# A change to a kernel

A Trainium2 kernel in Tile for eight cores. Each change is traced through the code before it is run; then its result is given, and at the end why.

## The inputs

From the reference program:

~~~python
kernel_name = 'mk_conv_attn_hybrid_d2_conv_nchw256_r2_1ec99b'
~~~

The reference program's inputs, by name, type and shape, before any split over the cores:

~~~text
x: bfloat16 [32, 128, 32, 32]
L0_conv_Wq: bfloat16 [128, 128]
L0_conv_bq: bfloat16 [128]
L0_conv_Wk: bfloat16 [128, 128]
L0_conv_bk: bfloat16 [128]
L0_conv_Wv: bfloat16 [128, 128]
L0_conv_bv: bfloat16 [128]
L1_attn_in_proj_w: bfloat16 [2, 512, 128]
L1_attn_conv_w: bfloat16 [2, 256, 4]
L1_attn_conv_b: bfloat16 [2, 256]
L1_attn_x_proj_w: bfloat16 [2, 48, 256]
L1_attn_dt_proj_w: bfloat16 [2, 256, 16]
L1_attn_dt_proj_b: bfloat16 [2, 256]
L1_attn_A_log: bfloat16 [2, 256, 16]
L1_attn_Dp: bfloat16 [2, 256]
L1_attn_out_proj_w: bfloat16 [2, 128, 256]
L1_attn_ln_g: bfloat16 [128]
L1_attn_ln_b: bfloat16 [128]
L1_attn_w1: bfloat16 [256, 128]
L1_attn_b1: bfloat16 [256]
L1_attn_w2: bfloat16 [128, 256]
L1_attn_b2: bfloat16 [128]
L1_ffn_attention_mask: bfloat16 [8, 1, 1, 2048]
L1_ffn_wr: bfloat16 [128, 1]
L1_ffn_br: bfloat16 [1]
L1_ffn_w1: bfloat16 [128, 512]
L1_ffn_b1: bfloat16 [512]
L1_ffn_w2: bfloat16 [512, 128]
L1_ffn_b2: bfloat16 [128]
~~~

## The kernel

This version passes the check below. Parts that the changes do not touch are left out, as marked.

~~~python
import numpy as np
import concourse.bass as bass
from concourse import mybir
from concourse.kernels.custom_comms.mesh import tile_mesh_allgather_device
F32 = mybir.dt.float32
BF = mybir.dt.bfloat16
ALU = mybir.AluOpType
AF = mybir.ActivationFunctionType
AX = mybir.AxisListType
GROUPS = [list(range(8))]
NB = 4
L = 1024
DS = 16
KK = 511
NDG = 2
# ... lines 16 to 18 left out
def kernel(tc, ins, outs):
    nc = tc.nc
    V, S, G, SY = nc.vector, nc.scalar, nc.gpsimd, nc.sync
    PSUM = bass.MemoryType.PSUM
    out = outs[0]
    import contextlib
    with contextlib.ExitStack() as es:
        cp = es.enter_context(tc.tile_pool(name="const", bufs=1))
        bp = es.enter_context(tc.tile_pool(name="batch", bufs=2))
        wp = es.enter_context(tc.tile_pool(name="work", bufs=1))
        po = es.enter_context(tc.tile_pool(name="po", bufs=2, space=PSUM))
        early = tc.tile_pool(name="early", bufs=1, space=PSUM)
        pe_ = early.__enter__()
        cur = {"pool": pe_, "tag": "w", "bufs": 2}
        def use(pool, tag, bufs):
            cur.update(pool=pool, tag=tag, bufs=bufs)
        def o_f():
            return cur["pool"].tile([128, 512], F32, name="o", tag=cur["tag"], bufs=cur["bufs"])
        def o_b():
            return cur["pool"].tile([128, 8, 128], BF, name="ob", tag=cur["tag"], bufs=cur["bufs"])
        BASE = "natural_log_exp_and_others"
        S.preload_act_table_set(BASE)
        act = S.activation
        cols = {"n": 0.0}
        raw_matmul, raw_transpose = nc.tensor.matmul, nc.tensor.transpose
        class PEng:
            def matmul(self, out, lhsT, rhs, **k):
                cols["n"] += out.free_size() * lhsT.shape[0] / 128.0
                return raw_matmul(out, lhsT=lhsT, rhs=rhs, **k)
            def transpose(self, out, a, b):
                cols["n"] += out.shape[-1]
                return raw_transpose(out, a, b)
        T = PEng()
        def cpy(dst, src):
            return act(dst, src, AF.Copy)
        def load_x(b):
            xb = wp.tile([128, L], BF, name="xb")
            SY.dma_start(out=xb[:], in_=ins["x"][b].rearrange("c h w -> c (h w)"))
            return xb
        xb0 = load_x(0)
        rr = {"n": 0}
        def dma(out, in_):
            rr["n"] += 1
            (SY if rr["n"] % 2 else S).dma_start(out=out, in_=in_)
        eye = np.eye(128, dtype=np.float32)
        tab = nc.inline_tensor(
            np.concatenate([eye, eye - 1.0 / 128.0, np.full((128, 128), 1.0 / 128.0, np.float32), np.ones((128, 128), np.float32)], axis=1),
            name="tab_mats",
        )
        mats = cp.tile([128, 4, 128], BF, name="mats")
        G.dma_start(out=mats[:].rearrange("p a b -> p (a b)"), in_=tab[:, :])
        zeros = cp.tile([128, 128], BF, name="zeros")
        V.memset(zeros[:], 0.0)
        zero = zeros[:]
        ident, cent, avg, ones = (mats[:, i, :] for i in range(4))
        def col(name, ap, k, eng=None):
            raw = cp.tile([128, k], BF, name=name + "_r")
            dma(raw[:], ap)
            t = cp.tile([128, k], F32, name=name)
            V.tensor_copy(t[:], raw[:])
            return t
        def colv(name, vec, k):
            return col(name, vec.rearrange("(k p) -> p k", p=128), k)
        def nat(name, ap, shape, tag=None):
            t = wp.tile(shape, BF, name=name, tag=tag) if tag else cp.tile(shape, BF, name=name)
            dma(t[:], ap)
            return t
        def transposed(dst, srcs, eng=None):
            i = 0
            while i < len(srcs):
                n = min(8, len(srcs) - i)
                o = o_b()
                for k in range(n):
                    rows = srcs[i + k].shape[0]
                    cols = srcs[i + k].shape[1]
                    T.transpose(o[:cols, k, :rows], srcs[i + k], ident[:rows, :rows])
                cpy(dst[:, i:i + n, :], o[:dst.shape[0], :n, :dst.shape[2]])
                i += n
        cdd = [nc.dram_tensor(f"cdd{i}", [16, 1024], BF) for i in range(4)]
        gin = [nc.dram_tensor(f"gin{i}", [128, 1024], BF) for i in range(NB)]
        gout = [nc.dram_tensor(f"gout{i}", [8, 128, 1024], BF) for i in range(NB)]
        wqkv_n = wp.tile([128, 3, 128], BF, name="wqkv_n", tag="hs", bufs=4)
        for i, k in enumerate(("Wq", "Wk", "Wv")):
            dma(wqkv_n[:, i, :], ins["L0_conv_" + k][:, :])
        wqkv = cp.tile([128, 3, 128], BF, name="wqkv")
        transposed(wqkv, [wqkv_n[:, i, :] for i in range(3)])
        bq = colv("bq", ins["L0_conv_bq"][:], 1)
        bk = colv("bk", ins["L0_conv_bk"][:], 1)
        bv = colv("bv", ins["L0_conv_bv"][:], 1)
        bqs = cp.tile([128, 1], F32, name="bqs")
        SC = float(128 ** -0.5)
# ... lines 110 to 219 stand in the diff
        def layernorm(src, emit):
            for h in range(2):
                c = o_f()
                T.matmul(c[:], lhsT=centf[:] if src.dtype == F32 else cent, rhs=src[:, H[h]], start=True, stop=True)
                sq = wp.tile([128, 512], BF, name="sq")
                act(sq[:], c[:], AF.Square)
                yield
                v = o_f()
                T.matmul(v[:], lhsT=avg, rhs=sq[:], start=True, stop=True)
                lv = wp.tile([128, 512], F32, name="lv")
                act(lv[:], v[:], AF.Ln, bias=eps[:, 0:1])
                rs = wp.tile([128, 512], F32, name="rstd")
                act(rs[:], lv[:], AF.Exp, scale=-0.5)
                emit(h, c, rs)
                yield
        def attn(b):
            d = st[b] = {k: {} for k in ("xc", "sz", "dt", "uT", "dg", "yg")}
            xb = xb0 if b == 0 else load_x(b)
            yield
            q = wp.tile([128, L], BF, name="q", tag="s0")
            k = wp.tile([128, L], BF, name="k", tag="s1")
            for i, (dst, bias, sc) in enumerate(((q, bqs, SC), (k, bk, 1.0))):
                for h in range(2):
                    o = o_f()
                    T.matmul(o[:], lhsT=wqkv[:, i, :], rhs=xb[:, H[h]], start=True, stop=True)
                    act(dst[:, H[h]], o[:], AF.Identity, bias=bias[:, 0:1], scale=sc)
                yield
            vT = wp.tile([128, 8, 128], BF, name="vT", tag="s2")
            for h in range(2):
                o = o_f()
                for j in range(4):
                    m = h * 4 + j
                    T.matmul(o[:, j * 128:(j + 1) * 128], lhsT=xb[:, m * 128:(m + 1) * 128], rhs=wqkv[:, 2, :], start=True, stop=True)
                cpy(vT[:, h * 4:h * 4 + 4, :], o[:].rearrange("p (a c) -> p a c", a=4))
            yield
            t0 = bp.tile([128, L], F32, name="t0")
            d["t0"] = t0
            ET = {}
            def finish(nh):
                ob = o_f()
                for m in range(8):
                    T.matmul(ob[:], lhsT=ones, rhs=ET[nh][:, m, :], start=(m == 0), stop=(m == 7))
                rb = wp.tile([128, 512], F32, name="rb", tag="rstd")
                act(rb[:], ob[:], AF.Ln)
                act(rb[:], rb[:], AF.Exp, scale=-1.0)
                yield
                oa = o_f()
                for m in range(8):
                    T.matmul(oa[:], lhsT=vT[:, m, :], rhs=ET[nh][:, m, :], start=(m == 0), stop=(m == 7))
                av = wp.tile([128, 512], F32, name="av", tag="lv")
                V.tensor_tensor(av[:], oa[:], rb[:], op=ALU.mult)
                V.scalar_tensor_tensor(t0[:, H[nh]], av[:], bv[:, 0:1], xb[:, H[nh]], op0=ALU.add, op1=ALU.add)
                yield
            nd = wp.tile([128, 8, 128], BF, name="nd")
            def maxima(nb):
                mx2 = wp.tile([128, 2], F32, name="mx2", bufs=2)
                for h in range(2):
                    o = o_f()
                    T.matmul(o[:], lhsT=q[:, nb * 128:(nb + 1) * 128], rhs=k[:, H[h]], start=True, stop=True)
                    V.reduce_max(mx2[:, h:h + 1], o[:], axis=AX.X)
                nm = wp.tile([128, 1], F32, name="nm", bufs=2)
                V.tensor_reduce(nm[:], mx2[:], op=ALU.max, axis=AX.X, negate=True)
                V.tensor_scalar(nd[:, nb, :], ident, nm[:, 0:1], None, op0=ALU.mult)
            for nb in range(4):
                maxima(nb)
                yield
            for nh in range(2):
                ET[nh] = wp.tile([128, 8, 512], BF, name="ET", tag="et")
                for m in range(8):
                    o = o_f()
                    T.matmul(o[:], lhsT=k[:, m * 128:(m + 1) * 128], rhs=q[:, H[nh]], start=True, stop=False)
                    T.matmul(o[:], lhsT=ones, rhs=nd[:, nh * 4:nh * 4 + 4, :].rearrange("p a c -> p (a c)"), start=False, stop=True)
                    act(ET[nh][:, m, :], o[:], AF.Exp)
                    if m % 2:
                        if nh == 0:
                            maxima(4 + m // 2)
                        yield
                yield from finish(nh)
        def pre0(b):
            d = st[b]
            xp = d["xp"] = [wp.tile([128, L + 4], BF, name=f"xp{r}", tag=f"s{r}") for r in range(2)]
            for r in range(2):
                V.memset(xp[r][:, 0:4], 0.0)
            def emit(h, c, rs):
                V.tensor_tensor(xp[0][:, 4 + h * 512:4 + (h + 1) * 512], c[:], rs[:], op=ALU.mult)
# ... lines 305 to 310 stand in the diff
            pa = bp.tile([128, 4, L], BF, name="pa", bufs=2)
            for t in range(2):
                i = r * 2 + t
                d["xc"][i], d["sz"][i] = pa[:, t, :], pa[:, 2 + t, :]
                for h in range(2):
                    o = o_f()
                    for k in range(4):
                        s0 = 1 + k + h * 512
# ... lines 319 to 337 stand in the diff
            o = o_f()
            for j in range(8):
                for hh in range(2):
                    for t in range(2):
# ... lines 342 to 357 stand in the diff
                d["dt"][i] = dt[:, t, :]
                for h in range(2):
                    o = o_f()
                    T.matmul(o[:], lhsT=dtw[:, i, :], rhs=xd[:16, H[h]], start=True, stop=True)
                    act(dt[:, t, H[h]], o[:], AF.Softplus, bias=dtb[:, i:i + 1])
            S.preload_act_table_set(BASE)
            yield 2
            uu = []
            for t in range(2):
                u = wp.tile([128, L], BF, name="u", tag="s5" if t == 0 else "s0")
                uu.append(u)
                V.tensor_tensor(
                    u[:].rearrange("p (j h q) -> p h j q", h=2, j=8),
                    dt[:, t, :].rearrange("p (h j q) -> p h j q", h=2, j=8),
                    pa[:, t, :].rearrange("p (h j q) -> p h j q", h=2, j=8),
                    op=ALU.mult,
                )
            yield
            for t in range(2):
                o = o_b()
                for j in range(8):
                    T.transpose(o[:, j, :], uu[t][:, j * 128:(j + 1) * 128], ident)
                uT = bp.tile([128, 8, 128], BF, name="uT", bufs=4)
                cpy(uT[:], o[:])
                d["uT"][2 * r + t] = uT
                yield
        U = [(b, i, s) for b in range(NB) for i in range(4) for s in range(DS)]
        TOT = len(U)
        cbs, at, bt_, hs_, hc_, yt = {}, {}, {}, {}, {}, {}
        def load_c(n):
            b, i, s = U[n]
            cbs[n // 4] = wp.tile([128, 4, L], BF, name="cb", bufs=2)
            SY.dma_start(out=cbs[n // 4][:], in_=cdd[(b * 2 + i // 2) % 4][s:s + 4, :].partition_broadcast(128))
        def decay(n):
            b, i, s = U[n]
            at[n] = wp.tile([128, L], F32, name="a", bufs=6)
            act(at[n][:], st[b]["dt"][i], AF.Exp, scale=aneg[:, i, s:s + 1])
        def inject(n):
            b, i, s = U[n]
            dg, uT = st[b]["dg"][i // 2], st[b]["uT"][i]
            bt_[n] = pb.tile([128, L], F32, name="bps")
            for j in range(8):
                for h in range(2):
                    c0 = h * 512 + j * 64
                    T.matmul(bt_[n][:, c0:c0 + 64], lhsT=uT[h * 64:h * 64 + 64, j, :], rhs=dg[h * 64:h * 64 + 64, j, :, s], start=True, stop=True)
        def scan(n):
            hs_[n] = wp.tile([128, L], BF, name="hs", bufs=4)
            V.tensor_tensor_scan(hs_[n][:], at.pop(n)[:], bt_.pop(n)[:], 0.0, ALU.mult, ALU.add)
        def weigh(n):
            hc_[n] = wp.tile([128, L], BF, name="hc", bufs=4)
            G.tensor_tensor(hc_[n][:], hs_.pop(n)[:], cbs[n // 4][:, n % 4, :], op=ALU.mult)
        def collect(n):
            b, i, s = U[n]
            d = st[b]
            if s == 0:
                yt[0] = py.tile([128, L], F32, name="y")
                for h in range(2):
                    T.matmul(yt[0][:, H[h]], lhsT=ddp[:, i, :], rhs=d["xc"][i][:, H[h]], start=True, stop=False)
            hc = hc_.pop(n)
            for h in range(2):
                T.matmul(yt[0][:, H[h]], lhsT=ident, rhs=hc[:, H[h]], start=False, stop=(s == DS - 1))
            if s == DS - 1:
                yg = wp.tile([128, L], BF, name=f"yg{i}")
                V.tensor_tensor(yg[:], yt[0][:], d["sz"][i], op=ALU.mult)
                d["yg"][i] = yg
        def keep_warm(want):
            while cols["n"] < want:
                T.matmul(yt[0][:, 0:512], lhsT=zero, rhs=mats[:].rearrange("p a b -> p (a b)"), start=False, stop=False)
        def post_m(b):
            d = st[b]
            m = wp.tile([128, L], BF, name="m", tag="m")
            d["m"] = m
# ... lines 430 to 436 stand in the diff
            d = st[b]
            m = d["m"]
            hn = wp.tile([128, L], BF, name="hn", tag="s0")
            def emit(h, c, rs):
                V.tensor_tensor(hn[:, H[h]], c[:], rs[:], op=ALU.mult)
            yield from layernorm(m, emit)
            hid = [wp.tile([128, L], BF, name=f"hid{k}", tag=("s2", "s5")[k]) for k in range(2)]
# ... lines 444 to 461 stand in the diff
            def emit2(h, c, rs):
                V.tensor_tensor(x2f[:, H[h]], c[:], rs[:], op=ALU.mult)
                G.tensor_copy(x2[:, H[h]], x2f[:, H[h]])
# ... lines 465 to 484 stand in the diff
            G.tensor_tensor(base[:], t1[:], x2f[:], op=ALU.add)
            d["sel"] = (wi, rank, base, x2)
            yield
        def postB(b):
            while fill:
                fill.pop(0)()
            wi, rank, base, x2 = st[b]["sel"]
            fh = wp.tile([128, 4, L], BF, name="fh", tag="et")
# ... lines 493 to 507 stand in the diff
            yield 1
            swb = wp.tile([128, L], BF, name="swb", tag="E")
            for h in range(2):
                o = o_f()
                T.matmul(o[:], lhsT=ones, rhs=swd[:, h * 4:h * 4 + 4, :].rearrange("p a c -> p (a c)"), start=True, stop=True)
                cpy(swb[:, H[h]], o[:])
            yield
            res = wp.tile([128, L], BF, name="res", tag="m")
# ... lines 516 to 524 stand in the diff
            yield
            tile_mesh_allgather_device(tc, gout[b][:, :, :], gin[b][:, :], replica_groups=GROUPS)
            def store():
                for r in range(8):
                    SY.dma_start(out=out[r * NB + b].rearrange("c h w -> c (h w)"), in_=gout[b][r])
            later.append(store)
            yield
        def step(g, *where):
            if where:
                use(*where)
            v = next(g, "end")
            rest["n"] = v if isinstance(v, int) else 0
            rest["hold"] = v == "hold"
# ... lines 538 to 549 stand in the diff
        early.__exit__(None, None, None)
        pb = es.enter_context(tc.tile_pool(name="pb", bufs=2, space=PSUM, reuse_waits="tile"))
        py = es.enter_context(tc.tile_pool(name="py", bufs=1, space=PSUM, reuse_waits="tile"))
        use(po, "o", 2)
        def side(b):
            j = []
# ... lines 556 to 575 stand in the diff
            jobs = []
            for b in range(NB):
                jobs += side(b)
                credit, hold, late_n = 0.0, 0, None
# ... lines 580 to 586 stand in the diff
                            advance(jobs)
                    if not rest["hold"]:
                        for _ in range(2 if n else AHEAD):
                            if made < min(n + AHEAD, TOT - 1) + 1:
                                decay(made)
                                made += 1
                    assert made > n
                    if n + 1 < TOT:
                        inject(n + 1)
                    scan(n)
                    weigh(n)
                    if n % 4 == 0 and n + 4 < TOT:
                        load_c(n + 4)
                    if n >= LATE:
                        collect(n - LATE)
                    credit = min(credit + RATES[b], 3.0)
                    while jobs and credit >= 1.0 and n >= max(jobs[0][0], hold):
                        credit -= 1.0
                        advance(jobs)
                        hold = n + rest["n"]
                    if fill and n % 64 > 3:
                        fill.pop(0)()
                    if later:
                        late_n = late_n or n + 10
                        if n == late_n:
                            later.pop()()
                            late_n = None
                    if n >= LATE and U[n - LATE][2] < DS - 1:
                        keep_warm(2500)
            while jobs:
                if not step(jobs[0][1]):
                    jobs.pop(0)
            while later:
                later.pop()()
            for n in range(TOT - LATE, TOT):
                collect(n)
        with tc.manual_schedule(engines={mybir.EngineType.Activation}):
            for g in (post_m(NB - 1), post(NB - 1), postB(NB - 1)):
                while step(g):
                    pass
            later.pop()()
~~~

## The check

Each version is built for the chip and then run in the instruction-level simulator with its race detector on. The run must end, and the outputs must be finite and agree with the reference within bounds. A version can fail by a data race, a semaphore race, a deadlock, NaN or inf, wrong values, a read of memory that it has not written, or a refusal by the build. The simulator fills memory that was never written with NaN and refuses most reads of bytes that still belong to an earlier tile. Tile gives a tile its slot at its first write; tiles of one tag take their slots in the order in which the code first writes them, while other ready work may be reordered; a deadlock over slots is found when the kernel is built. The race detector takes semaphore waits and drains, with what follows from them, as order. Queue order serves between TensorE's matmuls and transposes, except in the row-tile case below; on another engine it does not order a compute instruction's write after an earlier compute instruction's read, whatever the distance. It also counts as data races, when nothing orders them, two engines on one PSUM bank and 32-partition quadrant, reads included; two matmuls from different row tiles of one tiling mode into one bank and quadrant; and two Pool instructions in which different Q7 cores both read or both write the same 16 partitions, the cores being counted from each operand's start partition. A wait on an engine's compute instruction covers its earlier compute instructions. Most reads of SBUF or PSUM bytes last written under another tensor's name are refused, padding included.

## Change 1, to the kernel above

~~~diff
--- before.py
+++ after.py
@@ -110,110 +110,120 @@
         V.tensor_scalar(bqs[:], bq[:], SC, None, op0=ALU.mult)
         eps = cp.tile([128, 1], F32, name="eps")
         V.memset(eps[:], 1e-5)
-        aneg = b1f = b2f = br = centf = convb = convw = cw = ddp = dgd = dpc = dtb = dtw = f1 = f2 = fb1 = fb2 = identf = lng = negtri = ow = w1g = w2s = wlin = wrb = wrf = xpw = zw = None
-        def prepare():
-            nonlocal aneg, b1f, b2f, br, centf, convb, convw, cw, ddp, dgd, dpc, dtb, dtw, f1, f2, fb1, fb2, identf, lng, negtri, ow, w1g, w2s, wlin, wrb, wrf, xpw, zw
-            centf = cp.tile([128, 128], F32, name="centf")
-            dma(out=centf[:], in_=tab[:, 128:256])
-            identf = cp.tile([128, 128], F32, name="identf")
-            dma(out=identf[:], in_=tab[:, 0:128])
-            convw = cp.tile([128, 4, 4], F32, name="convw")
-            cwr = cp.tile([128, 4, 4], BF, name="cwr")
-            for r in range(2):
-                dma(out=cwr[:, 2 * r:2 * r + 2, :], in_=ins["L1_attn_conv_w"][r].rearrange("(k p) c -> p k c", p=128))
-            V.tensor_copy(convw[:], cwr[:])
-            inp_n = nat("inp_n", ins["L1_attn_in_proj_w"][:, :, :].rearrange("r (k p) c -> p (r k) c", p=128), [128, 8, 128], tag="yg0")
-            cws = wp.tile([128, 16, 128], BF, name="cws", tag="cb", bufs=2)
-            for r in range(2):
-                for t in range(2):
-                    for k in range(4):
-                        G.tensor_scalar(cws[:, (r * 2 + t) * 4 + k, :], inp_n[:, r * 4 + t, :], convw[:, r * 2 + t, k:k + 1], None, op0=ALU.mult)
-            cw = cp.tile([128, 16, 128], BF, name="cw")
-            transposed(cw, [cws[:, i, :] for i in range(16)])
-            zw = cp.tile([128, 4, 128], BF, name="zw")
-            transposed(zw, [inp_n[:, r * 4 + 2 + t, :] for r in range(2) for t in range(2)])
-            xp_n = nat("xp_n", ins["L1_attn_x_proj_w"][:, :, :].rearrange("r e d -> e r d"), [48, 2, 256], tag="yg1")
-            xpw = cp.tile([128, 4, 48], BF, name="xpw")
+        W = {}
+        def w(name, shape, dt=BF):
+            W[name] = cp.tile(shape, dt, name=name)
+            return W[name]
+        def scaled(dst, r):
+            for t in range(2):
+                for k in range(4):
+                    G.tensor_scalar(dst[:, t * 4 + k, :], inp_n[:, r * 4 + t, :], convw[:, r * 2 + t, k:k + 1], None, op0=ALU.mult)
+        inp_n = nat("inp_n", ins["L1_attn_in_proj_w"][:, :, :].rearrange("r (k p) c -> p (r k) c", p=128), [128, 8, 128], tag="x2f")
+        cwr = cp.tile([128, 4, 4], BF, name="cwr")
+        for r in range(2):
+            dma(out=cwr[:, 2 * r:2 * r + 2, :], in_=ins["L1_attn_conv_w"][r].rearrange("(k p) c -> p k c", p=128))
+        xp_n = nat("xp_n", ins["L1_attn_x_proj_w"][:, :, :].rearrange("r e d -> e r d"), [48, 2, 256], tag="yg1")
+        dt_n = wp.tile([128, 4, 16], BF, name="dt_n", tag="yg2")
+        alog = cp.tile([128, 4, 16], BF, name="alog")
+        for r in range(2):
+            dma(out=dt_n[:, 2 * r:2 * r + 2, :], in_=ins["L1_attn_dt_proj_w"][r].rearrange("(k p) c -> p k c", p=128))
+            dma(out=alog[:, 2 * r:2 * r + 2, :], in_=ins["L1_attn_A_log"][r].rearrange("(k p) c -> p k c", p=128))
+        centf = cp.tile([128, 128], F32, name="centf")
+        dma(out=centf[:], in_=tab[:, 128:256])
+        convb = col("convb", ins["L1_attn_conv_b"][:, :].rearrange("r (k p) -> p (r k)", p=128), 4)
+        dtb = col("dtb", ins["L1_attn_dt_proj_b"][:, :].rearrange("r (k p) -> p (r k)", p=128), 4)
+        convw = cp.tile([128, 4, 4], F32, name="convw")
+        V.tensor_copy(convw[:], cwr[:])
+        cws0 = wp.tile([128, 8, 128], BF, name="cws0", tag="E")
+        scaled(cws0, 0)
+        cw = cp.tile([128, 16, 128], BF, name="cw")
+        zw = cp.tile([128, 4, 128], BF, name="zw")
+        xpw = cp.tile([128, 4, 48], BF, name="xpw")
+        dtw = cp.tile([16, 4, 128], BF, name="dtw")
+        aneg = cp.tile([128, 4, 16], F32, name="aneg")
+        dgd = [nc.dram_tensor(f"dgd{i}", [128, 8, 1024], BF) for i in range(NDG)]
+        ddp = cp.tile([128, 4, 128], BF, name="ddp")
+        mask = cp.tile([128, 64], BF, name="mask")
+        V.tensor_tensor(mask[:], mats[:, 0, 0:64], mats[:, 0, 64:128], op=ALU.add)
+        def prep_a():
+            yield
             transposed(xpw, [xp_n[:, r, t * 128:(t + 1) * 128] for r in range(2) for t in range(2)])
-            dt_n = wp.tile([128, 4, 16], BF, name="dt_n", tag="m")
-            for r in range(2):
-                dma(out=dt_n[:, 2 * r:2 * r + 2, :], in_=ins["L1_attn_dt_proj_w"][r].rearrange("(k p) c -> p k c", p=128))
-            dtw = cp.tile([16, 4, 128], BF, name="dtw")
+            act(aneg[:], alog[:], AF.Exp)
+            V.tensor_scalar(aneg[:], aneg[:], -1.0, None, op0=ALU.mult)
+            yield
             transposed(dtw, [dt_n[:, i, :] for i in range(4)])
             yield
-            convb = col("convb", ins["L1_attn_conv_b"][:, :].rearrange("r (k p) -> p (r k)", p=128), 4)
-            dtb = col("dtb", ins["L1_attn_dt_proj_b"][:, :].rearrange("r (k p) -> p (r k)", p=128), 4)
-            dpc = col("dpc", ins["L1_attn_Dp"][:, :].rearrange("r (k p) -> p (r k)", p=128), 4)
+            transposed(cw[:, 0:8, :], [cws0[:, i, :] for i in range(8)])
+            yield
+        def prep_b():
             zt = wp.tile([128, 1024], BF, name="zt", tag="t1")
             V.memset(zt[:], 0.0)
-            dgd = [nc.dram_tensor(f"dgd{i}", [128, 8, 1024], BF) for i in range(NDG)]
             for i in range(NDG):
                 SY.dma_start(out=dgd[i][:, :, :], in_=zt[:].unsqueeze(1).to_broadcast([128, 8, 1024]))
-            yield
-            alog = cp.tile([128, 4, 16], BF, name="alog")
-            for r in range(2):
-                dma(out=alog[:, 2 * r:2 * r + 2, :], in_=ins["L1_attn_A_log"][r].rearrange("(k p) c -> p k c", p=128))
-            aneg = cp.tile([128, 4, 16], F32, name="aneg")
-            act(aneg[:], alog[:], AF.Exp)
-            V.tensor_scalar(aneg[:], aneg[:], -1.0, None, op0=ALU.mult)
-            br = cp.tile([128, 1], F32, name="br")
+            dpc = col("dpc", ins["L1_attn_Dp"][:, :].rearrange("r (k p) -> p (r k)", p=128), 4)
+            for i in range(4):
+                G.tensor_scalar(ddp[:, i, :], ident, dpc[:, i:i + 1], None, op0=ALU.mult)
+            cws1 = wp.tile([128, 8, 128], BF, name="cws1", tag="E")
+            scaled(cws1, 1)
+            W["cws1"] = cws1
+            transposed(zw, [inp_n[:, r * 4 + 2 + t, :] for r in range(2) for t in range(2)])
+            yield
+        def prep_c():
+            transposed(cw[:, 8:16, :], [W["cws1"][:, i, :] for i in range(8)])
+            yield
+        def prep_d():
+            identf = w("identf", [128, 128], F32)
+            dma(out=identf[:], in_=tab[:, 0:128])
             brr = cp.tile([128, 1], BF, name="brr")
             dma(out=brr[:], in_=ins["L1_ffn_br"][:].partition_broadcast(128))
-            V.tensor_copy(br[:], brr[:])
-            yield
+            nt = np.zeros((128, 1024 + 896), np.float32)
+            for p in range(128):
+                nt[p, : 896 + p] = -1e-30
+            ntab = nc.inline_tensor(nt, name="tab_tri")
+            G.dma_start(out=w("negtri", [128, 1920])[:], in_=ntab[:, :])
+            op_n = nat("op_n", ins["L1_attn_out_proj_w"][:, :, :].rearrange("r c d -> c r d"), [128, 2, 256], tag="yg2")
+            w1_n = nat("w1_n", ins["L1_attn_w1"][:, :].rearrange("(k p) c -> p k c", p=128), [128, 2, 128], tag="yg3")
+            w2_n = nat("w2_n", ins["L1_attn_w2"][:, :], [128, 256], tag="x2")
+            lnb_r = cp.tile([128, 1], BF, name="lnb_r")
+            dma(out=lnb_r[:], in_=ins["L1_attn_ln_b"][:].rearrange("(k p) -> p k", p=128))
+            W["f1"] = nat("f1", ins["L1_ffn_w1"][:, :], [128, 512])
+            W["f2"] = nat("f2", ins["L1_ffn_w2"][:, :].rearrange("(k p) c -> p k c", p=128), [128, 4, 128])
+            wr = nat("wr", ins["L1_ffn_wr"][:, :], [128, 1])
+            yield 2
+            V.tensor_copy(w("br", [128, 1], F32)[:], brr[:])
             lng = colv("lng", ins["L1_attn_ln_g"][:], 1)
             b1 = colv("b1", ins["L1_attn_b1"][:], 2)
             b2 = colv("b2", ins["L1_attn_b2"][:], 1)
-            fb1 = colv("fb1", ins["L1_ffn_b1"][:], 4)
-            fb2 = colv("fb2", ins["L1_ffn_b2"][:], 1)
-            op_n = nat("op_n", ins["L1_attn_out_proj_w"][:, :, :].rearrange("r c d -> c r d"), [128, 2, 256], tag="yg2")
-            ow = cp.tile([128, 4, 128], BF, name="ow")
-            transposed(ow, [op_n[:, r, t * 128:(t + 1) * 128] for r in range(2) for t in range(2)])
-            w1_n = nat("w1_n", ins["L1_attn_w1"][:, :].rearrange("(k p) c -> p k c", p=128), [128, 2, 128], tag="yg3")
+            W["fb1"] = colv("fb1", ins["L1_ffn_b1"][:], 4)
+            W["fb2"] = colv("fb2", ins["L1_ffn_b2"][:], 1)
+            wrf = w("wrf", [128, 1], F32)
+            V.tensor_copy(wrf[:], wr[:])
+            V.tensor_scalar(w("wrb", [128, 128], F32)[:], ones, wrf[:, 0:1], None, op0=ALU.mult)
+            transposed(w("ow", [128, 4, 128]), [op_n[:, r, t * 128:(t + 1) * 128] for r in range(2) for t in range(2)])
+            yield
             w1t = cp.tile([128, 2, 128], BF, name="w1t")
             transposed(w1t, [w1_n[:, i, :] for i in range(2)])
-            w2_n = nat("w2_n", ins["L1_attn_w2"][:, :], [128, 256], tag="x2")
             w2t = cp.tile([128, 2, 128], BF, name="w2t")
             transposed(w2t, [w2_n[:, i * 128:(i + 1) * 128] for i in range(2)])
-            lnb_r = cp.tile([128, 1], BF, name="lnb_r")
-            dma(out=lnb_r[:], in_=ins["L1_attn_ln_b"][:].rearrange("(k p) -> p k", p=128))
-            b1f = cp.tile([128, 2], F32, name="b1f")
+            yield
+            b1f = w("b1f", [128, 2], F32)
             o = o_f()
             for k in range(2):
                 T.matmul(o[:, k:k + 1], lhsT=w1t[:, k, :], rhs=lnb_r[:], start=True, stop=True)
             V.tensor_tensor(b1f[:], o[:, 0:2], b1[:], op=ALU.add)
-            w1g = cp.tile([128, 2, 128], BF, name="w1g")
-            V.tensor_scalar(w1g[:], w1t[:], lng[:, 0:1], None, op0=ALU.mult)
+            V.tensor_scalar(w("w1g", [128, 2, 128])[:], w1t[:], lng[:, 0:1], None, op0=ALU.mult)
             o = o_f()
             for k in range(2):
                 T.matmul(o[:, :128], lhsT=w1_n[:, k, :], rhs=w2t[:, k, :], start=(k == 0), stop=(k == 1))
-            wlin = cp.tile([128, 128], BF, name="wlin")
-            V.tensor_scalar(wlin[:], o[:, :128], lng[:, 0:1], 0.01, op0=ALU.mult, op1=ALU.mult)
+            V.tensor_scalar(w("wlin", [128, 128])[:], o[:, :128], lng[:, 0:1], 0.01, op0=ALU.mult, op1=ALU.mult)
             b1h = cp.tile([128, 2], BF, name="b1h")
             V.tensor_copy(b1h[:], b1f[:])
+            yield
             o = o_f()
             for k in range(2):
                 T.matmul(o[:, 0:1], lhsT=w2t[:, k, :], rhs=b1h[:, k:k + 1], start=(k == 0), stop=(k == 1))
-            b2f = cp.tile([128, 1], F32, name="b2f")
-            V.scalar_tensor_tensor(b2f[:], o[:, 0:1], 0.01, b2[:], op0=ALU.mult, op1=ALU.add)
-            w2s = cp.tile([128, 2, 128], BF, name="w2s")
-            V.tensor_scalar(w2s[:], w2t[:], 0.99, None, op0=ALU.mult)
-            f1 = nat("f1", ins["L1_ffn_w1"][:, :], [128, 512])
-            f2 = nat("f2", ins["L1_ffn_w2"][:, :].rearrange("(k p) c -> p k c", p=128), [128, 4, 128])
-            wr = nat("wr", ins["L1_ffn_wr"][:, :], [128, 1])
-            wrf = cp.tile([128, 1], F32, name="wrf")
-            V.tensor_copy(wrf[:], wr[:])
-            wrb = cp.tile([128, 128], F32, name="wrb")
-            V.tensor_scalar(wrb[:], ones, wrf[:, 0:1], None, op0=ALU.mult)
-            ddp = cp.tile([128, 4, 128], BF, name="ddp")
-            for i in range(4):
-                V.tensor_scalar(ddp[:, i, :], ident, dpc[:, i:i + 1], None, op0=ALU.mult)
-            nt = np.zeros((128, 1024 + 896), np.float32)
-            for p in range(128):
-                nt[p, : 896 + p] = -1e-30
-            ntab = nc.inline_tensor(nt, name="tab_tri")
-            negtri = cp.tile([128, 1920], BF, name="negtri")
-            G.dma_start(out=negtri[:], in_=ntab[:, :])
+            V.scalar_tensor_tensor(w("b2f", [128, 1], F32)[:], o[:, 0:1], 0.01, b2[:], op0=ALU.mult, op1=ALU.add)
+            V.tensor_scalar(w("w2s", [128, 2, 128])[:], w2t[:], 0.99, None, op0=ALU.mult)
             yield
         H = [slice(0, 512), slice(512, 1024)]
         st, fill, later = {}, [], []
@@ -305,6 +315,15 @@
             yield from layernorm(d["t0"], emit)
             G.tensor_copy(xp[1][:, 4:4 + L], xp[0][:, 4 + L - 1:3:-1])
             yield from direction(b, 0)
+        def gate(b, r):
+            xp = st[b]["xp"][r]
+            for t in range(2):
+                for h in range(2):
+                    o = o_f()
+                    T.matmul(o[:], lhsT=zw[:, r * 2 + t, :], rhs=xp[:, 4 + h * 512:4 + (h + 1) * 512], start=True, stop=True)
+                    act(st[b]["sz"][2 * r + t][:, H[h]], o[:], AF.Silu)
+            S.preload_act_table_set(BASE)
+            yield
         def direction(b, r):
             d = st[b]
             xp = d["xp"][r]
@@ -319,19 +338,16 @@
                         T.matmul(o[:], lhsT=cw[:, i * 4 + k, :], rhs=xp[:, s0:s0 + 512], start=(k == 0), stop=(k == 3))
                     act(pa[:, t, H[h]], o[:], AF.Silu, bias=convb[:, i:i + 1])
                 yield "hold"
-            for t in range(2):
-                for h in range(2):
-                    o = o_f()
-                    T.matmul(o[:], lhsT=zw[:, r * 2 + t, :], rhs=xp[:, 4 + h * 512:4 + (h + 1) * 512], start=True, stop=True)
-                    act(pa[:, 2 + t, H[h]], o[:], AF.Silu)
-            S.preload_act_table_set(BASE)
-            yield
+            first = b == 0 and r == 0
+            if not first:
+                yield from gate(b, r)
+            ev = V.tensor_copy if first else cpy
             xd = wp.tile([48, L], BF, name="xd")
             for h in range(2):
                 o = o_f()
                 for t in range(2):
                     T.matmul(o[:48, :], lhsT=xpw[:, r * 2 + t, :], rhs=pa[:, t, H[h]], start=(t == 0), stop=(t == 1))
-                cpy(xd[:, H[h]], o[:48, :])
+                ev(xd[:, H[h]], o[:48, :])
             cd = cdd[(b * 2 + r) % 4]
             SY.dma_start(out=cd[:, :], in_=xd[32:48, :])
             yield
@@ -342,16 +358,26 @@
                         c0 = hh * 512 + j * 64
                         T.matmul(o[hh * 64:hh * 64 + 64, j * 16:(j + 1) * 16], lhsT=pa[:, t, c0:c0 + 64], rhs=xpw[:, r * 2 + t, 16:32], start=(t == 0), stop=(t == 1))
             bt = wp.tile([128, 8, 16], BF, name="bt", bufs=2)
-            cpy(bt[:], o[:, :128].rearrange("p (j s) -> p j s", j=8))
-            dd = dgd[(b * 2 + r) % NDG]
-            for hh in range(2):
-                base = dd[hh * 64:hh * 64 + 64, :, 0:16]
-                diag = bass.AP(tensor=base.tensor, offset=base.offset, ap=[[8192 + 16, 64], [1024, 8], [1, 16]])
-                SY.dma_start(out=diag, in_=bt[hh * 64:hh * 64 + 64, :, :])
-            yield
+            ev(bt[:], o[:, :128].rearrange("p (j s) -> p j s", j=8))
             dg = bp.tile([128, 8, 64, 16], BF, name="dg")
             d["dg"][r] = dg
-            SY.dma_start(out=dg[:].rearrange("p j q s -> p (j q s)"), in_=dd[:, :, :].rearrange("p j f -> p (j f)"))
+            if first:
+                yield
+                for c in range(4):
+                    (V if c < 2 else G).tensor_tensor(
+                        dg[:, :, :, 4 * c:4 * c + 4],
+                        bt[:, :, 4 * c:4 * c + 4].unsqueeze(2).to_broadcast([128, 8, 64, 4]),
+                        mask[:].unsqueeze(1).unsqueeze(3).to_broadcast([128, 8, 64, 4]),
+                        op=ALU.mult,
+                    )
+            else:
+                dd = dgd[(b * 2 + r) % NDG]
+                for hh in range(2):
+                    base = dd[hh * 64:hh * 64 + 64, :, 0:16]
+                    diag = bass.AP(tensor=base.tensor, offset=base.offset, ap=[[8192 + 16, 64], [1024, 8], [1, 16]])
+                    SY.dma_start(out=diag, in_=bt[hh * 64:hh * 64 + 64, :, :])
+                yield
+                SY.dma_start(out=dg[:].rearrange("p j q s -> p (j q s)"), in_=dd[:, :, :].rearrange("p j f -> p (j f)"))
             dt = bp.tile([128, 2, L], BF, name="dt", bufs=2)
             for t in range(2):
                 i = r * 2 + t
@@ -430,7 +456,7 @@
             for h in range(2):
                 o = o_f()
                 for i in range(4):
-                    T.matmul(o[:], lhsT=ow[:, i, :], rhs=d["yg"][i][:, H[h]], start=(i == 0), stop=(i == 3))
+                    T.matmul(o[:], lhsT=W["ow"][:, i, :], rhs=d["yg"][i][:, H[h]], start=(i == 0), stop=(i == 3))
                 cpy(m[:, H[h]], o[:])
             yield
         def post(b):
@@ -444,18 +470,18 @@
             for k in range(2):
                 for h in range(2):
                     o = o_f()
-                    T.matmul(o[:], lhsT=w1g[:, k, :], rhs=hn[:, H[h]], start=True, stop=True)
-                    act(hid[k][:, H[h]], o[:], AF.Relu, bias=b1f[:, k:k + 1])
+                    T.matmul(o[:], lhsT=W["w1g"][:, k, :], rhs=hn[:, H[h]], start=True, stop=True)
+                    act(hid[k][:, H[h]], o[:], AF.Relu, bias=W["b1f"][:, k:k + 1])
                 yield
             t1 = wp.tile([128, L], F32, name="t1")
             for h in range(2):
                 o = o_f()
-                T.matmul(o[:], lhsT=identf[:], rhs=d["t0"][:, H[h]], start=True, stop=False)
+                T.matmul(o[:], lhsT=W["identf"][:], rhs=d["t0"][:, H[h]], start=True, stop=False)
                 T.matmul(o[:], lhsT=ident, rhs=m[:, H[h]], start=False, stop=False)
-                T.matmul(o[:], lhsT=wlin[:], rhs=hn[:, H[h]], start=False, stop=False)
+                T.matmul(o[:], lhsT=W["wlin"][:], rhs=hn[:, H[h]], start=False, stop=False)
                 for k in range(2):
-                    T.matmul(o[:], lhsT=w2s[:, k, :], rhs=hid[k][:, H[h]], start=False, stop=(k == 1))
-                act(t1[:, H[h]], o[:], AF.Identity, bias=b2f[:, 0:1])
+                    T.matmul(o[:], lhsT=W["w2s"][:, k, :], rhs=hid[k][:, H[h]], start=False, stop=(k == 1))
+                act(t1[:, H[h]], o[:], AF.Identity, bias=W["b2f"][:, 0:1])
                 yield
             x2 = wp.tile([128, L], BF, name="x2")
             x2f = wp.tile([128, L], F32, name="x2f")
@@ -465,20 +491,20 @@
             yield from layernorm(t1, emit2)
             o = o_f()
             for j in range(8):
-                T.matmul(o[:, j:j + 1], lhsT=x2f[:, j * 128:(j + 1) * 128], rhs=wrf[:], start=True, stop=True)
+                T.matmul(o[:, j:j + 1], lhsT=x2f[:, j * 128:(j + 1) * 128], rhs=W["wrf"][:], start=True, stop=True)
             wi = wp.tile([128, 8], F32, name="wi")
             cpy(wi[:], o[:, :8])
             yield
             wb = wp.tile([128, L], F32, name="wb", tag="wb")
             for h in range(2):
                 o = o_f()
-                T.matmul(o[:], lhsT=wrb[:], rhs=x2f[:, H[h]], start=True, stop=True)
+                T.matmul(o[:], lhsT=W["wrb"][:], rhs=x2f[:, H[h]], start=True, stop=True)
                 cpy(wb[:, H[h]], o[:])
             yield
             rank = wp.tile([128, 8], F32, name="rank")
             junk = wp.tile([128, L], BF, name="junk", tag="E")
             def count(j):
-                V.scalar_tensor_tensor(junk[:], wb[:], wi[:, j:j + 1], negtri[:, 896 - 128 * j:896 - 128 * j + L], op0=ALU.subtract, op1=ALU.is_gt, accum_out=rank[:, j:j + 1])
+                V.scalar_tensor_tensor(junk[:], wb[:], wi[:, j:j + 1], W["negtri"][:, 896 - 128 * j:896 - 128 * j + L], op0=ALU.subtract, op1=ALU.is_gt, accum_out=rank[:, j:j + 1])
             for j in range(8):
                 fill.append(lambda j=j: count(j))
             base = wp.tile([128, L], BF, name="base", tag="s3")
@@ -493,15 +519,15 @@
             for k in range(4):
                 for h in range(2):
                     o = o_f()
-                    T.matmul(o[:], lhsT=f1[:, k * 128:(k + 1) * 128], rhs=x2[:, H[h]], start=True, stop=True)
-                    act(fh[:, k, H[h]], o[:], AF.Gelu_apprx_tanh, bias=fb1[:, k:k + 1])
+                    T.matmul(o[:], lhsT=W["f1"][:, k * 128:(k + 1) * 128], rhs=x2[:, H[h]], start=True, stop=True)
+                    act(fh[:, k, H[h]], o[:], AF.Gelu_apprx_tanh, bias=W["fb1"][:, k:k + 1])
                 if k == 1:
                     yield "hold"
             S.preload_act_table_set(BASE)
             sel = wp.tile([128, 8], F32, name="sel")
             V.tensor_scalar(sel[:], rank[:], KK - 0.5, None, op0=ALU.is_lt)
             sw = wp.tile([128, 8], F32, name="sw")
-            V.scalar_tensor_tensor(sw[:], wi[:], br[:, 0:1], sel[:], op0=ALU.add, op1=ALU.mult)
+            V.scalar_tensor_tensor(sw[:], wi[:], W["br"][:, 0:1], sel[:], op0=ALU.add, op1=ALU.mult)
             swd = wp.tile([128, 8, 128], BF, name="swd", tag="s5")
             for j in range(8):
                 V.tensor_scalar(swd[:, j, :], ident, sw[:, j:j + 1], None, op0=ALU.mult)
@@ -516,9 +542,9 @@
             for h in range(2):
                 o = o_f()
                 for k in range(4):
-                    T.matmul(o[:], lhsT=f2[:, k, :], rhs=fh[:, k, H[h]], start=(k == 0), stop=(k == 3))
+                    T.matmul(o[:], lhsT=W["f2"][:, k, :], rhs=fh[:, k, H[h]], start=(k == 0), stop=(k == 3))
                 yw = wp.tile([128, 512], BF, name="yw", bufs=2)
-                V.scalar_tensor_tensor(yw[:], o[:], fb2[:, 0:1], swb[:, H[h]], op0=ALU.add, op1=ALU.mult)
+                V.scalar_tensor_tensor(yw[:], o[:], W["fb2"][:, 0:1], swb[:, H[h]], op0=ALU.add, op1=ALU.mult)
                 V.tensor_tensor(res[:, H[h]], yw[:], base[:, H[h]], op=ALU.add)
                 yield
             SY.dma_start(out=gin[b][:, :], in_=res[:])
@@ -538,12 +564,16 @@
             return v != "end"
         rest = {"n": 0}
         EO, EW = (pe_, "eo", 4), (pe_, "w", 2)
-        prep, a0 = prepare(), attn(0)
-        while step(a0, *EO):
-            step(prep, *EW)
-        while step(prep, *EW):
-            pass
-        with tc.manual_schedule(engines={mybir.EngineType.Activation}):
+        ALL = {mybir.EngineType.PE, mybir.EngineType.DVE, mybir.EngineType.Activation, mybir.EngineType.Pool}
+        with tc.manual_schedule(engines=ALL):
+            prep, a0 = prep_a(), attn(0)
+            n = 0
+            while step(a0, *EO):
+                n += 1
+                if n > 2:
+                    step(prep, *EW)
+            while step(prep, *EW):
+                pass
             p0 = pre0(0)
             while step(p0, *EO):
                 pass
@@ -556,20 +586,24 @@
             if b > 0:
                 j.append((64 * b + 3, post_m(b - 1)))
                 j.append((0, post(b - 1)))
+            if b == 0:
+                j += [(0, prep_b()), (0, gate(0, 0)), (0, prep_c())]
             j.append((0, direction(b, 1)))
+            if b == 0:
+                j.append((0, prep_d()))
             if b > 0:
                 j.append((0, postB(b - 1)))
             if b + 1 < NB:
                 j.append((0, attn(b + 1)))
                 j.append((0, pre0(b + 1)))
             return j
-        RATES = [0.9, 1.25, 1.25, 1.1]
+        RATES = [1.15, 1.25, 1.25, 1.1]
         AHEAD, LATE = 5, 3
         def advance(jobs):
             if not step(jobs[0][1]):
                 jobs.pop(0)
         with contextlib.ExitStack() as ms:
-            ms.enter_context(tc.manual_schedule(engines={mybir.EngineType.PE, mybir.EngineType.DVE, mybir.EngineType.Activation, mybir.EngineType.Pool}))
+            ms.enter_context(tc.manual_schedule(engines=ALL))
             load_c(0)
             made = 0
             inject(0)
@@ -580,7 +614,7 @@
                 for n in range(64 * b, 64 * b + 64):
                     cols["n"] = 0.0
                     if n % 64 == 32 - AHEAD - 1:
-                        while jobs and jobs[0][1].__name__ in ("post_m", "post", "direction"):
+                        while jobs and jobs[0][1].__name__ not in ("prep_d", "postB", "attn", "pre0"):
                             advance(jobs)
                     if n % 64 == 64 - AHEAD - 1 and b + 1 < NB:
                         while jobs and True:
~~~

### Trace

1. Hunks in order.
 - Hunk 1: `prepare()` becomes top-level loads plus `prep_a` to `prep_d`. `inp_n` moves to tag `x2f`, `xp_n` stays on `yg1`, and `dt_n` goes to `yg2`. `cws` splits into `cws0` and `cws1` on tag `E`. A `mask` [128,64] is new, and late weights go into dict `W`.
 - Hunk 2: the z-projection moves from `direction` to a generator `gate(b, r)`, which reads `xp[r]` and `zw` and writes `sz` (part of `pa`).
 - Hunk 3: `direction` yields from `gate` unless `b == 0 and r == 0`. `ev` picks V or the Activation copy.
 - Hunk 4: for that first direction `dg` is made from `bt` and `mask` on V and G, without the DRAM trip.
 - Hunks 5 to 9: names become `W[...]` lookups.
 - Hunk 10: attn(0), prep_a and pre0(0) run under `manual_schedule(engines=ALL)`.
 - Hunk 11: the b == 0 jobs now begin with prep_b, gate(0,0), prep_c, direction(0,1), prep_d. RATES[0] becomes 1.15, and the drain test at n = 26 changes.

2. `mask` and direct `dg`. `mask` adds identity columns 0:64 and 64:128, so `mask[p, q]` is 1 where q = p mod 64. The DRAM path places row pp of a half at element `(8192 + 16) * pp + 1024 * j + s`, which is f = 16*pp + s, so q = pp. The product `bt[p, j, s] * mask[p, q]` has the same content. The operand shapes are [128, 8, 64, 4], three free dims, like the existing `u` multiply. V takes s 0..7 and G takes s 8..15, disjoint bytes, all in SBUF. The values are right.

3. Tag `E`. `cws0` is read by the transposes in prep_a. `cws1` is first written in prep_b and read in prep_c. `junk` follows in post(0), inside the b = 1 jobs. Each write follows the earlier tile's last read in code order, so no cycle appears.

4. Tag `yg2`: `dt_n`, then `op_n` (prep_d), then the `yg2` of collect. Could `yg2` be written before `op_n`, so that `op_n` waits for post_m(0)? At n = 26 the loop `while jobs and jobs[0][1].__name__ not in ("prep_d", ...)` drains through direction(0,1), so prep_d starts at about n = 26 or 27 and its transposes come a few units later. The i = 2 result is written by collect(47) at n = 50. `w1_n` on `yg3` is read before n = 66. The order is sound.

5. When does `sz` exist for its reader? With credit 1.15, n = 0 runs prep_b's body, n = 1 ends it, and n = 2 runs gate(0,0). The first read of `sz[0]` is collect(15) at n = 18. That is in time. `zw` is written in prep_b, before the gate.

6. What does gate(0,0) read, and is it still there? It takes `xp = st[b]["xp"][r]` and uses `rhs=xp[:, 4 + h * 512:...]`. For r = 0 that tile comes from `wp.tile([128, L + 4], BF, name=f"xp{r}", tag=f"s{r}")`, which is tag `s0`, in pool `wp` with `bufs=1` and no override. There is one slot.

7. Who else takes `s0` between pre0(0) and n = 2? The unchanged tail of direction says `u = wp.tile([128, L], BF, name="u", tag="s5" if t == 0 else "s0")`. In direction(0,0), reached through `yield from direction(b, 0)`, the t = 1 tile `u` is on `s0`. Its first write is the V multiply of `dt[:, 1, :]` and `pa[:, 1, :]`. Before the change this was sound: the z matmuls stood ahead of it in the same generator, so every reader of `xp0` on PE preceded that write.

8. Does gate(0,0) run before that write now? `while step(p0, *EO): pass` drives pre0(0) to its end, direction(0,0) included, inside the early block. `if not first: yield from gate(b, r)` skips the gate there. The separate `gate(0, 0)` object is only stepped by `advance(jobs)` at n = 2 of the main loop. So code order is: write `u[1]` (slot `s0`), transpose `uu[1]`, and much later PE reads `xp0`.

9. Follow the waits.
 - The V multiply into `u[1]` needs the single `s0` slot, which is held by `xp0` until all its accessors finish. Those accessors include the four matmuls of gate(0,0).
 - PE executes `T.transpose(o[:, j, :], uu[t][:, ...], ident)` for t = 1 in direction(0,0). These need `u[1]` written.
 - Gate(0,0)'s matmuls come later on PE. Both blocks put PE under manual scheduling with `ALL`, so inside each block PE keeps the code's order, the gate's matmuls behind `inject(0)`, and they likely do not get ahead of the transposes.
 - The cycle is: `u[1]` write on V, release of `xp0`, gate matmuls on PE, transposes of `uu[1]` on PE, `u[1]` write on V.

10. Could the cycle be broken elsewhere? A second slot would need `bufs` on tag `s0`; neither `xp` nor `u` passes one, and the pool has 1. Another copy of `xp0` exists only reversed, in `xp[1]` on `s1`, and the gate for r = 0 reads `xp[0]`. `inject(0)` and the main loop's units also stand behind those transposes on PE. The V queue is stuck as well, since `scan(0)` reads the tile that `inject(0)` writes. No line closes it.

11. Is it a stale read instead? That would require `u[1]` to receive the slot while `xp0` still has a pending reader. Release depends on all accessors of a tile, the later gate reads among them, so the write is held back rather than allowed through. The failure is an unsatisfiable slot wait, found while the kernel is built.

12. Other directions: direction(0,1) and all those for b ≥ 1 run their gate inside the generator, before `u`. The tile on `s0` there waits only on earlier code. The fault is confined to the first direction.

13. Weighing: the new `dg`, the prep tags and the `sz` timing hold. The deferred gate leaves `xp0` alive across `u[1]` on the same one-slot tag, with PE order fixed inside each block, and this likely holds on every schedule. The forecast is a slot deadlock reported at build, ahead of any simulated value. A lesser possibility is that it surfaces as a read of `xp0` bytes that have passed to `u`.

Verdict before the run: it deadlocks (chance of passing: 4 in 100).

### Result

The version deadlocked.

~~~text
concourse.bass_interp.DeadlockException: Deadlock detected!
Tile xb_4114 (needed by I-4115, InstDMACopy from kernel.py::56) is waiting for a slot of tag 'xb' (without tag= or offset=, a tile's tag is its name) of pool 'work' (bufs=1); all of that tag's slots are held by xb_1427.
Tile u_551 (needed by I-552, InstTensorTensor from kernel.py::395) is waiting for a slot of tag 's0' of pool 'work' (bufs=1); all of that tag's slots are held by xp0_433.
Tile cb_776 (needed by I-777, InstDMACopy from kernel.py::416) is waiting for a slot of tag 'cb' (without tag= or offset=, a tile's tag is its name) of pool 'work' (bufs=2); all of that tag's slots are held by cb_585, cb_635.
If the tiles on a line above must be live at the same time, raise bufs= for their tag or give some of them another tag.
Core 0, ins I-565, InstMatmult from kernel.py::50 deadlocked waiting for instruction I-552, InstTensorTensor from kernel.py::395 to complete in instruction I-565
Core 0, ins I-566, InstMatmult from kernel.py::50 deadlocked waiting for instruction I-552, InstTensorTensor from kernel.py::395 to complete in instruction I-566
Core 0, ins I-566, InstMatmult from kernel.py::50 deadlocked waiting for instruction I-565, InstMatmult from kernel.py::50 to start in instruction I-566
Core 0, ins I-567, InstMatmult from kernel.py::50 deadlocked waiting for instruction I-566, InstMatmult from kernel.py::50 to start in instruction I-567
Core 0, ins I-568, InstMatmult from kernel.py::50 deadlocked waiting for instruction I-566, InstMatmult from concourse/k
~~~

## Trying a fix

Steps 7 to 9 already found this fault. The message's u_551, written by I-552, waits for the one `s0` slot held by xp0_433, and matmuls I-565 and I-566 wait behind it. The first `u` for t = 1 needs a slot free of `xp0`; `s2` has equal size and finished readers.

~~~diff
--- before.py
+++ after.py
@@ -391,5 +391,5 @@
             uu = []
             for t in range(2):
-                u = wp.tile([128, L], BF, name="u", tag="s5" if t == 0 else "s0")
+                u = wp.tile([128, L], BF, name="u", tag="s5" if t == 0 else ("s2" if first else "s0"))
                 uu.append(u)
                 V.tensor_tensor(
~~~

The first direction's second `u` follows `vT` of attn(0) on `s2`, whose last matmuls precede pre0(0). Its own transposes precede `vT` of attn(1), so neither wait closes a cycle. Both tiles take 2048 bytes per partition, so the tag does not grow. `xp0` stays for gate(0, 0) at n = 2, and `s0` is free again before direction(0, 1). The remaining risk is a second fault in the preparation jobs that the deadlock hid; their recounted order looks sound. Chance of passing: 85 in 100.

The patched version passed the check.

The run confirms the cause: with the first direction's t = 1 `u` on `s2`, the build goes through and the check passes, so the patch cures the fault for the check. The patched version was not run on a chip. It gives up nothing of the change: the gate stays deferred, and directions after the first keep `s0`. The pass does not prove any hunk alone.

## Why change 1 failed

Tile frees a slot only after all accessors of its tile, those of a later job included. The message shows the consequence: `xp0_433` holds the one slot that pool `work` gives tag `s0`, and `u_551` waits for it. Before the change, the z matmuls stood ahead of the `u` multiply in `direction`, so the wait pointed only at earlier code.

On a chip. The build stops while the instructions are being ordered, so no program exists and nothing reaches a chip.

The trace in hindsight. The cause was found as reported. Steps 7 to 9 decided it, and step 10 rightly found no way out.

Step 1 is false in one place: "Hunk 11: ... and the drain test at n = 26 changes". The diff has 12 hunks, and the drain test stands in the twelfth.

Step 4 is false in its timing: "so prep_d starts at about n = 26 or 27". With `RATES[0]` at 1.15 the credits alone end `direction(0, 1)` at n = 13, its `yield 2` included. So `prep_d` first steps at n = 14, and the loop at n = 26 finds nothing to drain. The conclusion of step 4 stands, since `op_n` and `w1_n` are then written and read earlier still.

Recounted and right: gate(0,0) first steps at n = 2 (credits 1.15, 1.30, 1.45), and `collect(15)` runs at n = 18 and `collect(47)` at n = 50.

The patched version settles the doubts about `mask`, the direct `dg`, tag `E` and tag `yg2` as far as the check goes. Step 13's lesser possibility, a stale read, did not occur; the build stopped first.

To carry over. When a change moves a reader of a tile into a later job, list every tile of the same tag first written between the old and new place of that read. If those tiles, together with the tag's other tiles still live, are at least as many as the tag's slots, check whether anything that the moved reader must follow, by data or by a fixed engine order, needs, directly or through another engine, a tile that must wait for the moved reader's slot.
